# A change to a kernel

A Trainium2 kernel in raw Bass. Each change is traced through the code before it is run; then its result is given, and at the end why.

## The inputs

From the reference program:

~~~python
kernel_name = 'mk_flamingo_gated_d2_seqx_r8_cc2f31'
~~~

The reference program's inputs, by name, type and shape:

~~~text
x: float32 [4, 256, 256]
ctx_512: float32 [4, 256, 64]
g_xattn: float32 [2]
g_ffn: float32 [2]
L0_xattn_Wq: float32 [64, 64]
L0_xattn_Wk: float32 [64, 64]
L0_xattn_gamma_raw: float32 []
L0_ffn_gate_weight: float32 [8, 256]
L0_ffn_gate_up_weights: float32 [8, 352, 256]
L0_ffn_down_weights: float32 [8, 256, 176]
L0_ffn_shared_gate_up: float32 [704, 256]
L0_ffn_shared_down: float32 [256, 352]
L1_xattn_Wq: float32 [2048, 256]
L1_xattn_w_kc_q: float32 [16, 128, 192]
L1_xattn_w_kc_kv: float32 [16, 128, 64]
L1_xattn_W_qr: float32 [16, 192, 64]
L1_xattn_W_kr: float32 [16, 64, 64]
L1_xattn_Wo: float32 [256, 2048]
L1_ffn_gate_w: float32 [256, 16]
L1_ffn_expert_bias: float32 [16]
L1_ffn_shared_gate_w: float32 [256, 128]
L1_ffn_shared_up_w: float32 [256, 128]
L1_ffn_shared_down_w: float32 [128, 256]
L1_ffn_experts_gate_up: float32 [16, 256, 256]
L1_ffn_experts_down: float32 [16, 128, 256]
~~~

## The kernel

This version passes the check below. Parts that the changes do not touch are left out, as marked.

~~~python
from contextlib import ExitStack
import numpy as np
import concourse.bass as bass
from concourse import mybir
F32 = mybir.dt.float32
F32R = mybir.dt.float32r
U32 = mybir.dt.uint32
I32 = mybir.dt.int32
BF16 = mybir.dt.bfloat16
ALU = mybir.AluOpType
ACT = mybir.ActivationFunctionType
AX_X = mybir.AxisListType.X
P = 128
B, S, D = 4, 256, 256
T = B * S
NT = T // P
KD = D // P
NCH = T // 512
C = 64
# ... lines 20 to 25 left out
E1, F1 = 16, 128
NBLK = 2 * T // P + E1 - 1
NGB, NYB = 4, 4
# ... lines 29 to 39 stand in the diff
WC = 2 * 2 * P + D
PW = 2 * D + 2 * CQ + 2 * C + 2 * D
# ... lines 42 to 46 left out
def build(nc, a, out):
    with ExitStack() as ctx:
        def sb(name, shape, dt=F32):
            return ctx.enter_context(nc.sbuf_tensor(name, shape, dt))
        def sem(name):
            return ctx.enter_context(nc.semaphore(name))
        def sems(prefix, *names):
# ... lines 54 to 60 stand in the diff
        iota = sb("iota", [P, E1])
        sel0 = sb("sel0", [E0, P])
        zero = sb("zero", [P, 512], F32R)
        gates = sb("gates", [P, 5])
        tg = sb("tg", [P, 5])
        cc = sb("cc", [P, 4])
        bn = sb("bn", [P, NT, 6])
        mv = sb("mv", [P, NT, 2])
        rstd = sb("rstd", [P, NT])
        var = sb("var", [P, NT])
        root = sb("root", [P, NT])
# ... lines 72 to 77 left out
        rg_h = sb("rg_h", [P, 2, KD, E1], F32R)
        rg_l = sb("rg_l", [P, 2, KD, E1], F32R)
        bias1 = sb("bias1", [P, E1])
        sc = sb("sc", [P, NT, E1])
# ... lines 82 to 88 left out
        idx8 = sb("idx8", [P, NT, 8], U32)
# ... lines 90 to 96 stand in the diff
        raw = [sb(f"ffn_raw{i}", [P, WC]) for i in range(2)]
        wt_h = [sb(f"ffn_w_h{i}", [P, WC], F32R) for i in range(2)]
        wt_l = [sb(f"ffn_w_l{i}", [P, WC], F32R) for i in range(2)]
        silu = [sb(f"silu{i}", [P, 512]) for i in range(2)]
        hid = [sb(f"hid{i}", [P, 512]) for i in range(2)]
        hid_h = [sb(f"hid_h{i}", [P, 512], F32R) for i in range(2)]
        hid_l = [sb(f"hid_l{i}", [P, 512], F32R) for i in range(2)]
        GU = 2 * 2 * P
        with ExitStack() as st:
            def lsb(name, shape, dt=F32):
                return st.enter_context(nc.sbuf_tensor(name, shape, dt))
# ... lines 108 to 122 left out
        with ExitStack() as st:
            def lsb(name, shape, dt=F32):
                return st.enter_context(nc.sbuf_tensor(name, shape, dt))
            cosq = lsb("cosq", [P, JT, S])
            sinq = lsb("sinq", [P, JT, S])
            w_h = [lsb(f"att_w_h{i}", [P, GOFF], F32R) for i in range(2)]
# ... lines 129 to 135 stand in the diff
            rden = lsb("rden", [P, 2, 2])
# ... lines 137 to 140 left out
        with ExitStack() as st:
            def lsb(name, shape, dt=F32):
                return st.enter_context(nc.sbuf_tensor(name, shape, dt))
            cells = lsb("moe_w", [P, E1 * CELL])
            cst = lsb("route_const", [P, NCST])
            ohs = lsb("one_hots", [P, NT, 2, E1])
            chosen = lsb("chosen", [P, NT, E1], BF16)
            wts = lsb("pick_weight", [P, NT, 2])
# ... lines 149 to 170 stand in the diff
            taken = lsb("route_taken", [1, NBLK, E1])
            owner = lsb("route_owner", [1, NBLK])
            first_of = lsb("route_first", [1, NBLK])
# ... lines 174 to 187 stand in the diff
            def __init__(self, eng, name):
                self.eng, self.sem, self.n = eng, sem(name), 0
            def did(self, ins):
                self.n += 1
                ins.then_inc(self.sem, 1)
            def wait(self):
                self.eng.wait_ge(self.sem, self.n)
            def link(self, ins):
                self.did(ins)
                self.wait()
# ... lines 198 to 203 left out
        s_gact, s_rgh, s_rgl, s_zz = sem("gates_activated"), sem("router_h_ready"), sem("router_l_ready"), sem("zero_ready")
# ... lines 205 to 214 left out
        s_wh, s_wl, s_fc = sems("att", "w_h_ready", "w_l_ready", "f_ready")
        s_q, s_cs, s_rp, s_qh, s_ql = sems(
            "q", "done", "cos_sin_ready", "rope_done", "stack_h_ready",
            "stack_l_ready")
        s_sc, s_nm, s_ex, s_rd, s_tr, s_ev = sems(
            "softmax", "scores_done", "max_ready", "exp_ready", "inverse_sum_ready",
            "probs_transposed", "probsT_ready")
        s_pn = [sem(f"softmax_probs{h}_ready") for h in range(2)]
        s_av, s_c, s_y, s_xa = sems(
# ... lines 224 to 231 stand in the diff
            "moe", "x_transposed", "xT_ready", "gateup_done", "silu_ready", "hidden_ready", "hidden_transposed",
# ... lines 233 to 244 stand in the diff
                for t in range(first, first + 4) if g is None else (first + 2 * g, first + 2 * g + 1):
                    seq.did(nc.vector.bn_stats(bn[:, t, :], x[:, t, :]))
                if g == 0:
                    return
                seq.wait()
# ... lines 250 to 254 left out
            def act_root(self, act):
                assert not self.by_bits
                act.wait_ge(self.var, self.i + 1)
                nc.scalar.activation(root[:, self.tiles], var[:, self.tiles], ACT.Sqrt).then_inc(self.root, 1)
            def scale(self, dve, seq):
                self.invert(dve, seq)
                self.refine(seq)
                self.apply(seq)
# ... lines 263 to 279 left out
            def refine(self, seq):
                r, w, v = rstd[:, self.tiles], root[:, self.tiles], var[:, self.tiles]
                seq.link(nc.vector.tensor_tensor(w, r, r, ALU.mult))
                seq.link(nc.vector.tensor_tensor(w, w, v, ALU.mult))
                seq.link(nc.vector.tensor_scalar(w, w, -0.5, 1.5, ALU.mult, ALU.add))
                seq.did(nc.vector.tensor_tensor(r, r, w, ALU.mult))
            def apply(self, seq):
                seq.wait()
                for t in range(4 * self.hf, 4 * self.hf + 4):
                    ins = nc.vector.tensor_scalar(xn[:, t, :], x[:, t, :], mv[:, t, 0:1], rstd[:, t:t + 1],
# ... lines 290 to 295 stand in the diff
                return bank[self.banks[g]][:].rearrange("p (k n) -> p k n", k=KD), xT_h[:, :, cols], xT_l[:, :, cols]
            def pe_transpose(self, pe):
                for g in range(2):
                    pe.wait_ge(self.ln, 2 * self.i + g + 1)
# ... lines 300 to 306 left out
            def act_high(self, act):
                for g in range(2):
                    b, h, _ = self.views(g)
                    act.wait_ge(self.tr, 2 * self.i + g + 1)
                    nc.scalar.activation(h, b, ACT.Copy).then_inc(self.h, 1)
            def low(self, dve):
                for g in range(2):
                    b, h, lo = self.views(g)
                    dve.wait_ge(self.h, 2 * self.i + g + 1)
                    nc.vector.tensor_tensor(lo, b, h, ALU.subtract).then_inc(self.l, 1)
# ... lines 317 to 319 left out
        first_norm, later_norm = sems("l0_att_norm", *norm_steps[0:3]) + [None] * 3, sems("norm", *norm_steps)
# ... lines 321 to 335 stand in the diff
                self.norm.pe_whole(pe)
                pe.wait_ge(s_rgl, 1)
                ne, cols = self.ne, slice(self.hf * 512, (self.hf + 1) * 512)
                parts = [(xh, rh, k) for xh, rh in ((xT_h, rg_h), (xT_h, rg_l), (xT_l, rg_h)) for k in range(KD)]
                for m, (xh, rh, k) in enumerate(parts):
                    last = nc.tensor.matmul(bank[self.tbank][0:ne, :], rh[:, self.layer, k, 0:ne], xh[:, k, cols],
                                            start=(m == 0), stop=(m == len(parts) - 1))
                last.then_inc(self.lT, 1)
            def act_logits(self, act):
                act.wait_ge(self.lT, self.hf + 1)
                nc.scalar.activation(lgT[0:self.ne, :], bank[self.tbank][0:self.ne, :],
                                     ACT.Copy).then_inc(self.lTc, 1)
            def pe_turn_logits(self, pe):
                pe.wait_ge(self.lTc, self.hf + 1)
                ne = self.ne
                for t in range(4):
                    last = nc.tensor.matmul(bank[self.lbank][:, t * ne:(t + 1) * ne], lgT[0:ne, t * P:(t + 1) * P],
                                            ident[0:ne, 0:ne], start=True, stop=True, is_transpose=True)
                last.then_inc(self.logit, 1)
# ... lines 355 to 395 left out
        def rows_pe(r, pe):
            pe.wait_ge(r.cTc, r.hf + 1)
            nc.tensor.matmul(bank[6][:], sel0[:], combT[:, r.hf * 512:(r.hf + 1) * 512],
                             start=True, stop=True).then_inc(r.row, 1)
        def comb_act(r, act):
            act.wait_ge(r.cT, r.hf + 1)
            nc.scalar.activation(combT[:, r.hf * 512:(r.hf + 1) * 512], bank[r.cbank][0:E0, :],
                                 ACT.Copy).then_inc(r.cTc, 1)
# ... lines 404 to 415 stand in the diff
            for t in range(t0, t0 + 4):
                seq.did(nc.vector.max(top8[:, t, :], sel[:, t, :]))
            seq.wait()
            for t in range(t0, t0 + 4):
                seq.did(nc.vector.max_index(idx8[:, t, :], top8[:, t, :], sel[:, t, :]))
            seq.wait()
            seq.link(nc.vector.tensor_copy(idxf[:, ts, :], idx8[:, ts, 0:2]))
            io = iota[:].unsqueeze(1).broadcast_to([P, 4, E1])
            for j in range(2):
                seq.did(nc.vector.tensor_tensor(ohs[:, ts, j, :], io, idxf[:, ts, j:j + 1].broadcast_to([P, 4, E1]),
                                                ALU.is_equal))
            seq.wait()
# ... lines 428 to 434 stand in the diff
            nc.tensor.matmul(ps[:, 0:4, :], tri[:, 0:P], chosen[:, t0:t0 + 4, :], start=True, stop=False,
                             skip_group_check=True)
            for t in range(t0):
                nc.tensor.matmul(ps[:, 0:5, :], tri[:, P:2 * P], chosen[:, t:t + 1, :].broadcast_to([P, 5, E1]),
                                 start=False, stop=False, skip_group_check=True)
            for t in range(3 + hf):
                last = nc.tensor.matmul(ps[:, t + 1:4 + hf, :], tri[:, P:2 * P],
# ... lines 442 to 454 stand in the diff
            dve.wait_ge(s_cst, 16)
# ... lines 456 to 475 left out
        def owners(seq):
# ... lines 477 to 488 left out
            seq.link(nc.vector.scalar_tensor_tensor(out=row_f[:], in0=owner[:], scalar=float(T), in1=first_of[:],
                                                    op0=ALU.mult, op1=ALU.add))
            seq.did(nc.vector.tensor_scalar(row_at[:], row_f[:], float(E1 * T - P), None, ALU.min))
# ... lines 492 to 527 stand in the diff
            seq.link(nc.vector.tensor_reduce(wts[:].rearrange("p t j -> p (t j)"),
                                             smul[:].rearrange("p t j e -> p (t j) e"), AX_X, ALU.add))
            seq.link(nc.vector.tensor_reduce(wsum[:], wts[:], AX_X, ALU.add))
            seq.link(nc.vector.tensor_scalar(wsum[:], wsum[:], 1e-20, None, ALU.add))
# ... lines 532 to 539 stand in the diff
                self.weights = a[f"w_ffn{layer}"]
                self.raw_g = [sem(f"l{layer}_ffn_raw_gateup{i}_loaded") for i in range(2)]
                self.raw_d = [sem(f"l{layer}_ffn_raw_down{i}_loaded") for i in range(2)]
                (self.wgh, self.wgl, self.wdh, self.wdl, self.gu, self.silu, self.prod, self.hid, self.hh, self.hl,
                 self.down, self.acc) = sems(
# ... lines 545 to 568 left out
            def low_gateup(self, pool, st):
                b = st.b
                pool.wait_ge(self.wgh, st.k + 1)
                nc.gpsimd.tensor_tensor(wt_l[b][:, 0:GU], raw[b][:, 0:GU], wt_h[b][:, 0:GU],
                                        ALU.subtract).then_inc(self.wgl, 1)
            def low_down(self, pool, st):
                b = st.b
                pool.wait_ge(self.wdh, st.k + 1)
                nc.gpsimd.tensor_tensor(wt_l[b][:, GU:WC], raw[b][:, GU:WC], wt_h[b][:, GU:WC],
                                        ALU.subtract).then_inc(self.wdl, 1)
            def split_gateup(self, act, st):
                act.wait_ge(self.raw_g[st.b], st.loads * 16)
                nc.scalar.activation(wt_h[st.b][:, 0:GU], raw[st.b][:, 0:GU], ACT.Copy).then_inc(self.wgh, 1)
            def split_down(self, act, st):
                act.wait_ge(self.raw_d[st.b], st.loads * 16)
                nc.scalar.activation(wt_h[st.b][:, GU:WC], raw[st.b][:, GU:WC], ACT.Copy).then_inc(self.wdh, 1)
# ... lines 585 to 587 left out
            def act_high(self, act, st):
                act.wait_ge(self.hid, st.k + 1)
                nc.scalar.activation(hid_h[st.b][:], hid[st.b][:], ACT.Copy).then_inc(self.hh, 1)
            def hidden(self, dve, st):
# ... lines 592 to 599 left out
                else:
                    nc.vector.tensor_tensor(silu[b][:], silu[b][:], up[:], ALU.mult).then_inc(self.prod, 1)
                    dve.wait_ge(self.prod, st.k + (1 - NSH * (st.hf + 1)))
                    nc.vector.tensor_tensor(hid[b][:], silu[b][:], rows[:, st.hf * 512:(st.hf + 1) * 512],
                                            ALU.mult).then_inc(self.hid, 1)
            def low_on_pool(self, st):
                return self.layer == 0 and st.c < N0 - 1
            def low(self, eng, vec, st):
                eng.wait_ge(self.hh, st.k + 1)
                vec.tensor_tensor(hid_l[st.b][:], hid[st.b][:], hid_h[st.b][:],
# ... lines 610 to 619 stand in the diff
                for j in range(2):
# ... lines 621 to 623 left out
                last.then_inc(self.acc, 1)
# ... lines 625 to 636 left out
            def clear_sum(self, pe, hf):
                if hf:
                    pe.wait_ge(self.acc, hf)
# ... lines 640 to 648 stand in the diff
                    for t in range(4):
# ... lines 650 to 658 stand in the diff
                    sp.wait_ge(self.wgl, c + 1)
# ... lines 660 to 678 left out
            def first_lows(self, pool):
                self.low_gateup(pool, Step(self.n, 0))
                self.low_down(pool, Step(self.n, 0))
                self.low_gateup(pool, Step(self.n, 1))
# ... lines 683 to 695 left out
            def first_splits(self, act):
                self.split_gateup(act, Step(self.n, 0))
                self.split_down(act, Step(self.n, 0))
                self.split_gateup(act, Step(self.n, 1))
# ... lines 700 to 724 left out
        class Step:
# ... lines 726 to 733 left out
            def plus(self, d):
# ... lines 735 to 756 stand in the diff
                n = min(4, NBLK - b)
                _, got = nc.values_load_multi_w_load_instructions(
# ... lines 759 to 761 left out
            def prog_sp(self, sp):
                sp.wait_ge(s_owner, 1)
                row = {}
                for b in range(NBLK):
                    if b % 4 == 0:
                        row.update(self.values(mybir.EngineType.SP, row_at, b, E1 * T - P))
                    if b == 0:
# ... lines 769 to 774 stand in the diff
                if b >= 2:
# ... lines 776 to 795 left out
            def down(self, pe, b, cell):
                pe.wait_ge(s_mhx, b + 1)
                if b >= 2:
# ... lines 799 to 808 stand in the diff
                    if b < NBLK:
# ... lines 810 to 844 left out
            def hidden(self, dve, b):
                dve.wait_ge(s_ms, b + 1)
                if b >= 2:
# ... lines 848 to 853 stand in the diff
                    dve.wait_ge(s_mdn, b - 1)
                nc.vector.tensor_copy(hmT[b % 2][:], bank[4 + b % 2][:, 0:P]).then_inc(s_mhx, 1)
            def prog_dve(self, dve):
                for b in range(NBLK + 1):
                    if b >= 1:
# ... lines 859 to 864 stand in the diff
# ... lines 865 to 868 left out
                    for t in (2 * g, 2 * g + 1):
                        dve.wait_ge(seq.sem, seq.n - 1)
# ... lines 871 to 888 left out
        ffn1 = Ffn(1, 1, ())
        ffn0_first, ffn1_first, ffn1_second = Step(N0, 0), Step(1, 0), Step(1, 1)
# ... lines 891 to 893 left out
        HN = NT // 2
# ... lines 895 to 915 left out
        NU, LAST_SLOTS = NT, 4
        Q_LOW_AT, LAST_Q_LOW_AT = (7,), ((3,), (1,))
        TURNED, VALUES = 2, 6
# ... lines 919 to 960 left out
        def late_sum(j, b):
            at = NU // 2 * (j - (NPAIR - 2)) + b if isinstance(j, int) else 0
# ... lines 963 to 969 stand in the diff
# ... lines 970 to 984 left out
        with nc.Block() as block:
            @block.sync
            def _(sp):
# ... lines 988 to 1015 left out
                def load_attention():
                    sp.wait_ge(s_upd, B)
                    for b in range(2):
                        sp.wait_ge(s_stored[b], 16 * (NPAIR // 2 - 1))
# ... lines 1020 to 1024 left out
                for b in range(2):
# ... lines 1026 to 1033 stand in the diff
                    for b in range(2):
# ... lines 1035 to 1037 left out
                        sp.wait_ge(s_rp, ii * (4 * JT) + 2 * JT * (b + 1))
                        load_rope_folds(ii * 2 + (b + 2), b)
                        clear_slots(ii * 2 + b)
                sp.wait_ge(s_rp, NPAIR * 2 * JT)
                sp.dma_start(cst[:], a["route"]).then_inc(s_cst, 16)
                sp.dma_start(cells[:], a["w_moe1"]).then_inc(s_cell, 16)
                blocks.prog_sp(sp)
                blocks.finish_sp(sp)
# ... lines 1046 to 1052 stand in the diff
                        ts = slice(HN * hf + 2 * g, HN * hf + 2 * g + 2)
# ... lines 1054 to 1056 left out
                        nc.gpsimd.tensor_tensor(x[:, ts, :], x[:, ts, :], xn[:, ts, :], ALU.add).then_inc(s_x1, 1)
# ... lines 1058 to 1062 left out
                def low_part(i, b, m):
                    cols = slice(m * WSTEP, (m + 1) * WSTEP)
                    pool.wait_ge(s_wh, i * WPARTS + (m + 1))
                    nc.gpsimd.tensor_tensor(w_l[b][:, cols], w_raw[b][:, cols], w_h[b][:, cols],
                                            ALU.subtract).then_inc(s_wl, 1)
                def slot(n, lap):
                    m = lap.weights(n)
                    if m is not None:
                        low_part(lap.i + 1, 1 - lap.b, m)
# ... lines 1072 to 1080 stand in the diff
                def fold(i):
# ... lines 1082 to 1279 left out
                q_step(0, 0, 4)
# ... lines 1281 to 1300 stand in the diff
            @block.scalar
            def _(act):
                for c in range(NCH):
                    act.wait_ge(s_ct, c + 1)
                    nc.scalar.activation(ctxT[:, c * 512:(c + 1) * 512], bank[c][0:C, :],
                                         ACT.Copy).then_inc(s_ctc, 1)
# ... lines 1307 to 1430 left out
                ffn0.prog_act(act, {1: lambda: rows_act(route[0][0], act),
# ... lines 1432 to 1435 left out
                                    2 * N0 - 6: lambda: first_high_parts(1)},
# ... lines 1437 to 1460 stand in the diff
# ... lines 1461 to 1610 left out
                def add(j, b):
                    dve.wait_ge(s_y, j * 4 + (b + 1))
                    nc.vector.scalar_tensor_tensor(
                        out=x[:, 2 * b:2 * b + 2, :], in0=bank[sum_bank(j, b)][:].rearrange("p (t d) -> p t d", t=2),
                        scalar=tg[:, 1:2], in1=x[:, 2 * b:2 * b + 2, :],
                        op0=ALU.mult, op1=ALU.add).then_inc(s_xa, 1)
# ... lines 1617 to 1654 left out
                cos_sin(0, 5)
# ... lines 1656 to 1680 stand in the diff
                dve.wait_ge(ffn1.acc, 2)
# ... lines 1682 to 1685 left out
    return np.repeat(np.sin(f), 2, axis=-1).astype(np.float32), np.repeat(np.cos(f), 2, axis=-1).astype(np.float32)
def constants():
# ... lines 1688 to 1699 left out
    tri = np.concatenate([np.triu(np.ones((P, P), np.float32), 1), np.ones((P, P), np.float32)], axis=1)
# ... lines 1701 to 1713 stand in the diff
        "cosq": pack(cq.T), "sinq": pack(sq_m), "trigk": trigk,
    }
def layouts(v):
    g = {}
    tiles = lambda t: t.reshape(NT, P, -1).transpose(1, 0, 2)
# ... lines 1719 to 1731 left out
    down = v["L0_ffn_down_weights"].transpose(0, 2, 1).reshape(P, R0, D)
# ... lines 1733 to 1758 left out
        pr.append(np.concatenate([w for m in cut for w in m] + kr, axis=1))
# ... lines 1760 to 1773 left out
~~~

## The check

Each version is built for the chip and then run in the instruction-level simulator with its race detector on. The run must end, and the outputs must be finite and agree with the reference within bounds. A version can fail by a data race, a semaphore race, a deadlock, NaN or inf, wrong values, a read of memory that it has not written, or a refusal by the build. The simulator fills memory that was never written with NaN and refuses most reads of bytes that still belong to an earlier tile.

## Change 1, to the kernel above

~~~diff
--- before.py
+++ after.py
@@ -29,11 +29,11 @@
 CLEARS = 8
 CELL = 2 * 2 * P + D
 SKIP = 4096
-C_THR, C_TRI, C_STEP, C_SUB = 0, 8, 264, 264 + NBLK + 1
+C_THR, C_TRI, C_SUB = 0, 8, 264
 C_CAP = C_SUB + NBLK
-C_VAL = C_CAP + E1
-C_LANE = C_VAL + 32
-NCST = C_LANE + P
+C_ID = C_CAP + E1
+NCST = C_ID + 2 * NT
+XW = D + 1
 H, KH, CQ, R = 16, 128, 192, 64
 NPAIR = H // 2
 JT = 2 * CQ // P
@@ -54,7 +54,8 @@
             return [sem(f"{prefix}_{n}") for n in names]
         bank = [ctx.enter_context(nc.psum_tensor(f"bank{i}", [P, 512], F32)) for i in range(8)]
         x = sb("x", [P, NT, D])
-        xn = sb("xn", [P, NT, D])
+        xn_id = sb("xn", [P, NT, XW])
+        xn = xn_id[:, :, 0:D]
         xT_h = sb("xT_h", [P, KD, T], F32R)
         xT_l = sb("xT_l", [P, KD, T], F32R)
         ident = sb("ident", [P, P])
@@ -90,7 +91,7 @@
         idxf = sb("idxf", [P, NT, 2])
         comb = sb("comb", [P, NT, E0])
         tri = sb("route_tri", [P, 2 * P], BF16)
-        blank = sb("blank", [P, D])
+        blank = sb("blank", [P, XW])
         combT = sb("combT", [E0, T])
         lgT = sb("lgT", [E1, 512])
         rows = sb("rows", [P, T])
@@ -129,7 +130,8 @@
             w_l = [lsb(f"att_w_l{i}", [P, GOFF], F32R) for i in range(2)]
             qr = [lsb(f"qr{i}", [P, 2, 512]) for i in range(2 * JT)]
             gap = lsb("att_gap", [P, 6144 - JT * 1024])
-            fo = [lsb(f"att_f{i}", [P, D]) for i in range(2)]
+            fo = [None, lsb("att_f1", [P, D])]
+            fo[0] = lsb("att_f0", [P, D])
             qs = [[lsb(f"qs{i}_{h}", [P, T], F32R) for h in range(2)] for i in range(2)]
             negm = lsb("negm", [P, 2, 2])
             den = lsb("den", [P, 2, 2])
@@ -149,22 +151,14 @@
             wsum = lsb("pick_weight_sum", [P, NT])
             cmp_n = lsb("route_cmp", [P, E1, 8])
             nblk = lsb("route_nblk", [P, E1])
-            umul = lsb("route_umul", [P, E1, E1])
             base = lsb("route_base", [P, E1])
-            off = lsb("route_off", [P, E1])
             capv = lsb("route_capv", [P, NT, E1])
-            slotv = lsb("route_slotv", [P, NT, E1])
             smul = lsb("route_smul", [P, NT, 2, E1])
             slot_u = lsb("route_slot_at", [P, 2 * NT], U32)
             slot_of = lsb("route_slot", [P, 2 * NT])
-            reach = lsb("route_reach", [P, 2 * NT, NBLK + 1])
-            in_blk = lsb("route_in_blk", [P, 2 * NT, NBLK])
-            blk_val = lsb("route_blk_val", [P, 2 * NT, 2, NBLK], BF16)
-            blk_of = lsb("route_blk", [P, 2 * NT])
-            lane = lsb("route_lane", [P, 2 * NT])
-            spread = lsb("route_spread", [P, 2 * NT, P], BF16)
-            past = lsb("route_past", [P, NBLK])
-            rows_f = lsb("route_rows_f", [P, NBLK])
+            route_gap = lsb("route_gap", [P, 560])
+            xb = lsb("moe_xn_second", [P, NT, XW])
+            umul = lsb("route_umul", [P, E1, E1])
             rows_u = lsb("route_rows", [P, NBLK], U32)
             ends = lsb("route_ends", [1, E1])
             below = lsb("route_below", [1, NBLK, E1])
@@ -174,14 +168,14 @@
             row_f = lsb("route_row_f", [1, NBLK])
             cell_at = lsb("route_cell_at", [1, NBLK], I32)
             row_at = lsb("route_row_at", [1, NBLK], I32)
-            xg = [lsb(f"moe_x{i}", [P, D]) for i in range(NGB)]
+            xg = [lsb(f"moe_x{i}", [P, XW]) for i in range(NGB)]
             xgT = [lsb(f"moe_xT{i}", [P, KD, P]) for i in range(2)]
             sil = [lsb(f"moe_silu{i}", [P, F1]) for i in range(2)]
             hm = [lsb(f"moe_hid{i}", [P, F1]) for i in range(2)]
             hmT = [lsb(f"moe_hidT{i}", [P, P]) for i in range(2)]
             ysb = [lsb(f"moe_y{i}", [P, D]) for i in range(NYB)]
             yback = [xn, lsb("moe_back", [P, NT, D])]
-        xn2 = nc.dram_tensor("xn_slots", (E1 * T, D), F32, kind="Internal").ap()
+        xn2 = nc.dram_tensor("xn_slots", (E1 * T, XW), F32, kind="Internal").ap()
         y2 = nc.dram_tensor("y_rows", (2 * T, D), F32, kind="Internal").ap()
         folds = nc.dram_tensor("folds", (NPAIR, P, FW), F32, kind="Internal").ap()
         class Seq:
@@ -224,8 +218,8 @@
             "values", "done", "ready", "projected", "added")
         s_cst, s_cell, s_clr, s_xsc = sems(
             "moe", "route_const_loaded", "w_loaded", "slots_cleared", "x_scattered")
-        s_chosen, s_rank, s_slot, s_spread, s_rows, s_owner, s_row_of = sems(
-            "moe_route", "chosen", "ranked", "slots_ready", "spread", "rows_summed", "owner_ready", "rows_ready")
+        s_chosen, s_rank, s_slot, s_ids, s_second, s_owner, s_row_of = sems(
+            "moe_route", "chosen", "ranked", "slots_ready", "ids_ready", "second_rows_ready", "owner_ready", "row_read")
         s_xg = [sem(f"moe_x{i}_loaded") for i in range(NGB)]
         s_ysc = [sem(f"moe_y{i}_scattered") for i in range(NYB)]
         s_mt, s_mx, s_mgu, s_ms, s_mh, s_mht, s_mhx, s_mdn, s_my = sems(
@@ -233,12 +227,14 @@
             "hiddenT_ready", "down_done", "y_ready")
         s_back = [sem(f"moe_back{i}_loaded") for i in range(NT // 2)]
         s_fin = sem("moe_added")
+        s_shift = sem("norm_shift_ready")
         class Norm:
             def __init__(self, sems_of, i, hf, banks, roots):
                 self.i, self.hf, self.banks = i, hf, banks
                 self.by_bits, self.roots = roots is None, roots
                 self.var, self.root, self.ln, self.tr, self.h, self.l = sems_of
                 self.tiles = slice(4 * hf, 4 * hf + 4)
+                self.shift = s_shift
             def stats(self, seq, g=None):
                 seq.wait()
                 first = 4 * self.hf
@@ -290,6 +286,17 @@
                                                   ALU.subtract, ALU.mult)
                     if t % 2:
                         ins.then_inc(self.ln, 1)
+            def act_apply(self, act):
+                act.wait_ge(self.shift, 1)
+                for t in range(4 * self.hf, 4 * self.hf + 4):
+                    ins = nc.scalar.activation(xn[:, t, :], x[:, t, :], ACT.Identity, bias=root[:, t:t + 1],
+                                               scale=rstd[:, t:t + 1])
+                    if t % 2:
+                        ins.then_inc(self.ln, 1)
+            def shifts(self, seq):
+                seq.wait()
+                nc.vector.scalar_tensor_tensor(out=root[:, self.tiles], in0=mv[:, self.tiles, 0], scalar=-1.0,
+                                               in1=rstd[:, self.tiles], op0=ALU.mult, op1=ALU.mult).then_inc(self.shift, 1)
             def views(self, g):
                 t0 = 4 * self.hf + 2 * g
                 cols = slice(t0 * P, (t0 + 2) * P)
@@ -321,15 +328,15 @@
         n_l0att = [Norm(first_norm, hf, hf, None, hf + 1) for hf in range(2)]
         n_ffn0 = [Norm(later_norm, hf, hf, ((5, 6), (6, 7))[hf], (1, None)[hf]) for hf in range(2)]
         n_att = [Norm(later_norm, 2 + hf, hf, (6, 7), (None, 2)[hf]) for hf in range(2)]
-        n_ffn1 = [Norm(later_norm, 4 + hf, hf, (0, 1) if hf == 0 else (6, 7), 3 + hf) for hf in range(2)]
-        route_sems = [sems("l0_route", "logitsT_done", "logitsT_ready", "logits_done", "activated", "shifted", "comb_ready", "comb_transposed",
-                           "combT_ready", "rows_done", "rows_ready"),
-                      sems("l1_route", "logitsT_done", "logitsT_ready", "logits_done", "activated") + [None] * 6]
+        n_ffn1 = [Norm(later_norm, 4 + hf, hf, (0, 1) if hf == 0 else (6, 7), (3, None)[hf]) for hf in range(2)]
+        route_sems = sems("l0_route", "logitsT_done", "logitsT_ready", "logits_done", "activated", "shifted", "comb_ready",
+                          "comb_transposed", "combT_ready", "rows_done", "rows_ready")
+        s_logit1, s_sigmoid1 = sems("l1_route", "logits_done", "scores_ready")
         class Router:
             def __init__(self, layer, hf, norm, tbank, lbank, cbank=None):
                 self.layer, self.hf, self.norm, self.tbank, self.lbank, self.cbank = layer, hf, norm, tbank, lbank, cbank
                 self.ne = (E0, E1)[layer]
-                self.lT, self.lTc, self.logit, self.act, self.shift, self.comb, self.cT, self.cTc, self.row, self.rowc = route_sems[layer]
+                self.lT, self.lTc, self.logit, self.act, self.shift, self.comb, self.cT, self.cTc, self.row, self.rowc = route_sems
                 self.ts = slice(4 * hf, 4 * hf + 4)
                 self.lg = bank[lbank][:, 0:4 * self.ne].rearrange("p (t e) -> p t e", e=self.ne)
             def pe_logits(self, pe):
@@ -404,12 +411,27 @@
         def rows_act(r, act):
             act.wait_ge(r.row, r.hf + 1)
             nc.scalar.activation(rows[:, r.hf * 512:(r.hf + 1) * 512], bank[6][:], ACT.Copy).then_inc(r.rowc, 1)
-        def route1_act(r, act):
-            act.wait_ge(r.logit, r.hf + 1)
-            nc.scalar.activation(sc[:, r.ts, :], r.lg, ACT.Sigmoid).then_inc(r.act, 1)
-        def choose1(r, dve, seq):
-            ts, t0 = r.ts, 4 * r.hf
-            dve.wait_ge(r.act, r.hf + 1)
+        def logits1(hf):
+            return bank[2][:, hf * 2 * 4 * E1:(hf * 2 + 1) * 4 * E1].rearrange("p (t e) -> p t e", e=E1)
+        def logits1_pe(pe, hf):
+            norm, first = n_ffn1[hf], True
+            for n, xp, rg in ((norm.h, xT_h, rg_h), (None, xT_h, rg_l), (norm.l, xT_l, rg_h)):
+                for g in range(2):
+                    if n is not None:
+                        pe.wait_ge(n, 2 * norm.i + g + 1)
+                    for t in (2 * g, 2 * g + 1):
+                        for k in range(KD):
+                            last = nc.tensor.matmul(logits1(hf)[:, t, :], xp[:, k, (4 * hf + t) * P:(4 * hf + t + 1) * P],
+                                                    rg[:, 1, k, :], start=first, stop=xp is xT_l and k == KD - 1,
+                                                    skip_group_check=True)
+                            first = False
+            last.then_inc(s_logit1, 1)
+        def route1_act(act, hf):
+            act.wait_ge(s_logit1, hf + 1)
+            nc.scalar.activation(sc[:, 4 * hf:4 * hf + 4, :], logits1(hf), ACT.Sigmoid).then_inc(s_sigmoid1, 1)
+        def choose1(hf, dve, seq):
+            ts, t0 = slice(4 * hf, 4 * hf + 4), 4 * hf
+            dve.wait_ge(s_sigmoid1, hf + 1)
             dve.wait_ge(s_rg, 48)
             seq.link(nc.vector.tensor_tensor(sel[:, ts, :], sc[:, ts, :],
                                              bias1[:].unsqueeze(1).broadcast_to([P, 4, E1]), ALU.add))
@@ -428,7 +450,7 @@
             nc.vector.tensor_tensor(chosen[:, ts, :], ohs[:, ts, 0, :], ohs[:, ts, 1, :],
                                     ALU.add).then_inc(s_chosen, 1)
         ranks = [bank[2][:, 4 * E1:8 * E1].rearrange("p (t e) -> p t e", e=E1),
-                 bank[7][:, 0:5 * E1].rearrange("p (t e) -> p t e", e=E1)]
+                 bank[2][:, 12 * E1:17 * E1].rearrange("p (t e) -> p t e", e=E1)]
         def rank_pe(pe, hf):
             pe.wait_ge(s_chosen, hf + 1)
             ps, t0 = ranks[hf], 4 * hf
@@ -442,13 +464,6 @@
                                         chosen[:, t0 + t:t0 + t + 1, :].broadcast_to([P, 3 + hf - t, E1]),
                                         start=False, stop=(t == 2 + hf), skip_group_check=True)
             last.then_inc(s_rank, 1)
-        def rows_pe1(pe):
-            pe.wait_ge(s_spread, 1)
-            for c in range(2 * NT):
-                last = nc.tensor.matmul(bank[6][:, 0:2 * NBLK], spread[:, c, :],
-                                        blk_val[:, c, :, :].rearrange("p v b -> p (v b)"),
-                                        start=(c == 0), stop=(c == 2 * NT - 1))
-            last.then_inc(s_rows, 1)
         def slots(dve, seq, hf):
             ts = slice(4 * hf, 4 * hf + 4)
             dve.wait_ge(s_rank, hf + 1)
@@ -492,36 +507,6 @@
             seq.link(nc.vector.tensor_scalar(cell_at[:], owner[:], float(E1 - 1), float(CELL), ALU.min,
                                              ALU.mult))
             nc.vector.tensor_copy(owner[:], row_f[:]).then_inc(s_owner, 1)
-        def place(dve, seq):
-            seq.link(nc.vector.scalar_tensor_tensor(out=off[:], in0=base[:], scalar=float(P),
-                                                    in1=cst[:, C_CAP:C_CAP + E1], op0=ALU.mult, op1=ALU.subtract))
-            seq.link(nc.vector.tensor_tensor(slotv[:], capv[:], off[:].unsqueeze(1).broadcast_to([P, NT, E1]),
-                                             ALU.add))
-            seq.link(nc.vector.tensor_tensor(smul[:], ohs[:], slotv[:].unsqueeze(2).broadcast_to([P, NT, 2, E1]),
-                                             ALU.mult))
-            seq.link(nc.vector.tensor_reduce(slot_of[:], smul[:].rearrange("p t j e -> p (t j) e"), AX_X, ALU.add))
-            seq.link(nc.vector.tensor_tensor(
-                reach[:], slot_of[:].unsqueeze(2).broadcast_to([P, 2 * NT, NBLK + 1]),
-                cst[:, C_STEP:C_STEP + NBLK + 1].unsqueeze(1).broadcast_to([P, 2 * NT, NBLK + 1]), ALU.is_ge))
-            seq.did(nc.vector.tensor_reduce(blk_of[:], reach[:, :, 1:NBLK + 1], AX_X, ALU.add))
-            seq.link(nc.vector.tensor_tensor(in_blk[:], reach[:, :, 0:NBLK], reach[:, :, 1:NBLK + 1],
-                                             ALU.subtract))
-            seq.did(nc.vector.tensor_tensor(
-                blk_val[:], in_blk[:].unsqueeze(2).broadcast_to([P, 2 * NT, 2, NBLK]),
-                cst[:, C_VAL:C_VAL + 4 * NT].rearrange("p (c v) -> p c v", v=2).unsqueeze(3).broadcast_to(
-                    [P, 2 * NT, 2, NBLK]), ALU.mult))
-            seq.link(nc.vector.scalar_tensor_tensor(out=lane[:], in0=blk_of[:], scalar=-float(P), in1=slot_of[:],
-                                                    op0=ALU.mult, op1=ALU.add))
-            nc.vector.tensor_tensor(
-                spread[:], cst[:, C_LANE:C_LANE + P].unsqueeze(1).broadcast_to([P, 2 * NT, P]),
-                lane[:].unsqueeze(2).broadcast_to([P, 2 * NT, P]), ALU.is_equal).then_inc(s_spread, 1)
-        def rows_of(dve, seq):
-            hi, lo = bank[6][:, 0:NBLK], bank[6][:, NBLK:2 * NBLK]
-            dve.wait_ge(s_rows, 1)
-            seq.did(nc.vector.tensor_scalar(past[:], lo, 0.0, float(SKIP), ALU.is_equal, ALU.mult))
-            seq.link(nc.vector.tensor_scalar(rows_f[:], hi, float(P), -1.0, ALU.mult, ALU.add))
-            seq.link(nc.vector.tensor_tensor(rows_f[:], rows_f[:], lo, ALU.add))
-            nc.vector.tensor_tensor(rows_u[:], rows_f[:], past[:], ALU.add).then_inc(s_row_of, 1)
         def pick_weights(seq):
             seq.link(nc.vector.tensor_tensor(smul[:], ohs[:], sc[:].unsqueeze(2).broadcast_to([P, NT, 2, E1]),
                                              ALU.mult))
@@ -532,8 +517,7 @@
             seq.link(nc.vector.reciprocal(wsum[:], wsum[:]))
             seq.link(nc.vector.tensor_scalar(wsum[:], wsum[:], tg[:, 3:4], None, ALU.mult))
             seq.link(nc.vector.tensor_tensor(wts[:], wts[:], wsum[:].unsqueeze(2).broadcast_to([P, NT, 2]), ALU.mult))
-        route = [[Router(0, 0, n_ffn0[0], 5, 6, 7), Router(0, 1, n_ffn0[1], 7, 6, 7)],
-                 [Router(1, 0, n_ffn1[0], 1, 2), Router(1, 1, n_ffn1[1], 7, 6)]]
+        route = [[Router(0, 0, n_ffn0[0], 5, 6, 7), Router(0, 1, n_ffn0[1], 7, 6, 7)]]
         class Ffn:
             def __init__(self, layer, n, loops):
                 self.layer, self.n, self.loops = layer, n, loops
@@ -610,10 +594,11 @@
                                         ALU.subtract).then_inc(self.hl, 1)
             def add(self, dve, st):
                 dve.wait_ge(self.down, st.k + 1)
-                for t in range(4):
+                for j in range(2):
+                    t = 4 * st.hf + 2 * j
                     last = nc.vector.scalar_tensor_tensor(
-                        out=x[:, 4 * st.hf + t, :], in0=bank[4 + t // 2][:, (t % 2) * D:(t % 2 + 1) * D],
-                        scalar=tg[:, 3:4], in1=x[:, 4 * st.hf + t, :], op0=ALU.mult, op1=ALU.add)
+                        out=x[:, t:t + 2, :], in0=bank[4 + j][:].rearrange("p (t d) -> p t d", t=2),
+                        scalar=tg[:, 3:4], in1=x[:, t:t + 2, :], op0=ALU.mult, op1=ALU.add)
                 last.then_inc(self.acc, 1)
             def add_sum(self, dve, hf):
                 dve.wait_ge(self.down, self.n * (hf + 1))
@@ -640,9 +625,16 @@
                 for j in range(2):
                     nc.tensor.matmul(bank[4 + j][:], zero[:, 0:P], zero[:], start=True, stop=False,
                                      skip_group_check=True)
+            def pe_down_whole(self, pe, st):
+                if st.k:
+                    pe.wait_ge(self.acc, st.k)
+                pe.wait_ge(self.hid, st.k + 1)
+                for t in range(4):
+                    last = nc.tensor.matmul(bank[4 + t // 2][:, (t % 2) * D:(t % 2 + 1) * D],
+                                            hid[st.b][:, t * P:(t + 1) * P], raw[st.b][:, GU:WC],
+                                            start=(t % 2 == 0), stop=True, skip_group_check=True)
+                last.then_inc(self.down, 1)
             def pe_down(self, pe, st):
-                if self.layer == 1 and (st.loop or st.k):
-                    pe.wait_ge(self.acc, st.k)
                 pe.wait_ge(self.wdl, st.k + 1)
                 for hp, wps in ((hid_h, (wt_h, wt_l)), (hid_l, (wt_h,))):
                     pe.wait_ge(self.hh if hp is hid_h else self.hl, st.k + 1)
@@ -650,9 +642,7 @@
                         for wp in wps:
                             last = nc.tensor.matmul(bank[4 + t // 2][:, (t % 2) * D:(t % 2 + 1) * D],
                                                     hp[st.b][:, t * P:(t + 1) * P], wp[st.b][:, GU:WC],
-                                                    start=(self.layer == 1 and t % 2 == 0 and hp is hid_h
-                                                           and wp is wt_h),
-                                                    stop=(hp is hid_l), skip_group_check=True)
+                                                    start=False, stop=(hp is hid_l), skip_group_check=True)
                 last.then_inc(self.down, 1)
             def prog_sp(self, sp, hooks):
                 for c in range(2):
@@ -735,22 +725,29 @@
                 return Step(self.n, self.c + d, self.ii)
         class Blocks:
             def place(self, pool, hf):
-                pool.wait_ge(s_clr, 16 * CLEARS)
+                if hf == 0:
+                    pool.wait_ge(s_clr, 16 * CLEARS)
+                    pool.wait_ge(s_cst, 16)
+                    for rows_j, j in ((xn_id, 0), (xb, 1)):
+                        nc.gpsimd.tensor_copy(rows_j[:, :, D:XW],
+                                              cst[:, C_ID + j * NT:C_ID + (j + 1) * NT].unsqueeze(2)).then_inc(s_ids, 1)
+                    pool.wait_ge(s_ids, 2)
+                pool.wait_ge(s_second, 2 * hf + 2)
                 pool.wait_ge(s_slot, hf + 1)
                 for t in range(4 * hf, 4 * hf + 4):
                     for c in (2 * t, 2 * t + 1):
                         nc.gpsimd.indirect_dma_start(
-                            xn2, bass.IndirectOffsetOnAxis(ap=slot_u[:, c:c + 1], axis=0), xn[:, t, :], None,
+                            xn2, bass.IndirectOffsetOnAxis(ap=slot_u[:, c:c + 1], axis=0), (xn_id, xb)[c % 2][:, t, :], None,
                             bounds_check=E1 * T - 1, oob_is_err=False).then_inc(s_xsc, 16)
             def scatter(self, pool, b):
                 pool.wait_ge(s_my, b + 1)
+                pool.wait_ge(s_row_of, b + 1)
                 nc.gpsimd.indirect_dma_start(
                     y2, bass.IndirectOffsetOnAxis(ap=rows_u[:, b:b + 1], axis=0), ysb[b % NYB][:], None,
                     bounds_check=2 * T - 1, oob_is_err=False).then_inc(s_ysc[b % NYB], 16)
             def prog_pool(self, pool):
                 self.place(pool, 0)
                 self.place(pool, 1)
-                pool.wait_ge(s_row_of, 1)
                 for b in range(NBLK):
                     self.scatter(pool, b)
             def values(self, eng, at, b, top):
@@ -769,6 +766,7 @@
                         sp.wait_ge(s_xsc, 16 * 2 * NT)
                     if b >= NGB:
                         sp.wait_ge(s_mt, b - NGB + 1)
+                        sp.wait_ge(s_row_of, b - NGB + 1)
                     sp.dma_start(xg[b % NGB][:], xn2[bass.ds(row[b], P), :]).then_inc(s_xg[b % NGB], 16)
             def turn(self, pe, b):
                 pe.wait_ge(s_xg[b % NGB], 16 * (b // NGB + 1))
@@ -799,10 +797,16 @@
                     pe.wait_ge(s_my, b - 1)
                 nc.tensor.matmul(bank[6 + b % 2][:, 0:D], hmT[b % 2][:], cells[:, bass.ds(cell + GU, D)],
                                  start=True, stop=True).then_inc(s_mdn, 1)
+            def warm(self, pe):
+                for n in range(11, 2 * NT + 1):
+                    pe.wait_ge(s_xsc, 16 * n)
+                    for _ in range(4):
+                        nc.tensor.matmul(bank[7][:], zero[:, 0:P], zero[:], start=True, stop=True)
             def prog_pe(self, pe):
                 pe.wait_ge(s_cell, 16)
                 pe.wait_ge(s_owner, 1)
                 cell = self.values(mybir.EngineType.PE, cell_at, 0, (E1 - 1) * CELL)
+                self.warm(pe)
                 self.turn(pe, 0)
                 self.turn(pe, 1)
                 for b in range(NBLK + 2):
@@ -848,6 +852,9 @@
                     dve.wait_ge(s_mht, b - 1)
                 nc.vector.tensor_tensor(hm[b % 2][:], sil[b % 2][:], bank[2 + b % 2][:, F1:2 * F1],
                                         ALU.mult).then_inc(s_mh, 1)
+            def row(self, dve, b):
+                dve.wait_ge(s_xg[b % NGB], 16 * (b // NGB + 1))
+                nc.vector.tensor_copy(rows_u[:, b:b + 1], xg[b % NGB][:, D:XW]).then_inc(s_row_of, 1)
             def hidden_turned(self, dve, b):
                 dve.wait_ge(s_mht, b + 1)
                 if b >= 2:
@@ -859,6 +866,7 @@
                         self.hidden_turned(dve, b - 1)
                     if b < NBLK:
                         self.hidden(dve, b)
+                        self.row(dve, b)
             def combine(self, dve, seq):
                 for g in range(NT // 2):
                     dve.wait_ge(s_back[g], 32)
@@ -963,7 +971,7 @@
             return (0, 1, 1, 1, 1, 1, 1, 3)[at] if at > 0 else 0
         def sum_bank(j, b):
             at = NU // 2 * (j - (NPAIR - 2)) + b if isinstance(j, int) else 0
-            return (3, 0, 3, 0, 3, 0, 3, 2)[at] if at > 0 else 3
+            return (3, 0, 3, 0, 3, 0, 3, 4)[at] if at > 0 else 3
         def bank_of(i, n):
             return FIRST_BANKS.get((i, n), n % 2) if isinstance(i, int) else n % 2
         def run_laps(slot, eng, last):
@@ -1026,8 +1034,8 @@
                     sp.sem_inc(s_g[b], 16)
                 def clear_slots(i):
                     sp.dma_start(xn2.rearrange("(c p n) d -> c p n d", c=CLEARS, p=P)[i],
-                                 blank[:].unsqueeze(1).broadcast_to([P, E1 * T // P // CLEARS, D])).then_inc(s_clr, 16)
-                sp.wait_ge(s_zz, 2)
+                                 blank[:].unsqueeze(1).broadcast_to([P, E1 * T // P // CLEARS, XW])).then_inc(s_clr, 16)
+                sp.wait_ge(s_zz, 3)
                 for i in range(NPAIR - 2, CLEARS):
                     clear_slots(i)
                 with sp.Fori(0, (NPAIR - 2) // 2) as ii:
@@ -1046,7 +1054,8 @@
             @block.gpsimd
             def _(pool):
                 nc.gpsimd.memset(hid[0][:], 0.0).then_inc(s_zz, 1)
-                nc.gpsimd.memset(blank[:], 0.0).then_inc(s_zz, 1)
+                nc.gpsimd.memset(blank[:, 0:D], 0.0).then_inc(s_zz, 1)
+                nc.gpsimd.memset(blank[:, D:XW], float(SKIP)).then_inc(s_zz, 1)
                 def add_norm(hf):
                     for g in range(2):
                         pool.wait_ge(n_l0att[hf].ln, 2 * hf + g + 1)
@@ -1072,9 +1081,9 @@
                 pool.wait_ge(ffn0.hl, 1)
                 ffn0.prog_pool(pool, {N0 + 6: lambda: low_part(0, 0, 0), N0 + 7: lambda: low_part(0, 0, 1),
                                       2 * N0 - 5: lambda: low_part(1, 1, 0), 2 * N0 - 4: lambda: low_part(1, 1, 1)})
-                ffn1.first_lows(pool)
+                for st in (ffn1_first, ffn1_second):
+                    ffn1.low_gateup(pool, st)
                 run_laps(slot, pool, {})
-                ffn1.low_down(pool, ffn1_second)
                 blocks.prog_pool(pool)
             @block.tensor
             def _(pe):
@@ -1281,20 +1290,19 @@
                 rope_step(0, 0, 1, 0)
                 q_step(0, 0, 5)
                 pe.wait_ge(s_cs, 10)
-                run_laps(slot, pe, {3: lambda: n_ffn1[0].pe_transpose(pe)})
-                route[1][0].pe_logits(pe)
-                route[1][0].pe_turn_logits(pe)
+                run_laps(slot, pe, {})
+                n_ffn1[0].pe_transpose(pe)
+                logits1_pe(pe, 0)
                 ffn1.gateup(pe, ffn1_first)
+                rank_pe(pe, 0)
                 n_ffn1[1].pe_transpose(pe)
-                rank_pe(pe, 0)
-                route[1][1].pe_logits(pe)
-                route[1][1].pe_turn_logits(pe)
+                logits1_pe(pe, 1)
                 pe.wait_ge(s_slot, 1)
                 rank_pe(pe, 1)
+                ffn1.pe_down_whole(pe, ffn1_first)
+                pe.wait_ge(s_owner, 1)
                 ffn1.gateup(pe, ffn1_second)
-                ffn1.pe_down(pe, ffn1_first)
-                rows_pe1(pe)
-                ffn1.pe_down(pe, ffn1_second)
+                ffn1.pe_down_whole(pe, ffn1_second)
                 pe.wait_ge(ffn1.hid, 2)
                 pe.wait_ge(ffn1.acc, 2)
                 blocks.prog_pe(pe)
@@ -1437,24 +1445,32 @@
                               {0: lambda: comb_act(route[0][0], act), N0 + 2: second_rows})
                 def split_first_tile():
                     act.wait_ge(ffn0.down, 2 * N0)
-                    ffn1.first_splits(act)
-                    ffn1.split_down(act, ffn1_second)
+                    for st in (ffn1_first, ffn1_second):
+                        ffn1.split_gateup(act, st)
                 act.sem_inc(s_ev, 1)
                 act.sem_inc(s_c, 1)
                 n_att[1].act_root(act)
                 n_att[1].act_high(act)
                 split_first_tile()
                 q_high(0, 0, 0)
-                run_laps(slot, act, {2: lambda: n_ffn1[0].act_root(act), 3: lambda: n_ffn1[0].act_high(act)})
-                n_ffn1[1].act_root(act)
-                route[1][0].act_logits(act)
-                route1_act(route[1][0], act)
+                def table(func):
+                    nc.scalar.activation(root[:, 0:1], tg[:, 0:1], func)
+                def second_rows_copy(hf):
+                    for g in range(2):
+                        ts = slice(4 * hf + 2 * g, 4 * hf + 2 * g + 2)
+                        act.wait_ge(n_ffn1[hf].ln, 2 * n_ffn1[hf].i + g + 1)
+                        nc.scalar.activation(xb[:, ts, 0:D], xn[:, ts, :], ACT.Copy).then_inc(s_second, 1)
+                run_laps(slot, act, {})
+                n_ffn1[0].act_root(act)
+                n_ffn1[0].act_high(act)
+                second_rows_copy(0)
+                route1_act(act, 0)
+                n_ffn1[1].act_apply(act)
                 n_ffn1[1].act_high(act)
-                route[1][1].act_logits(act)
-                route1_act(route[1][1], act)
+                second_rows_copy(1)
+                route1_act(act, 1)
                 for k in (ffn1_first, ffn1_second):
                     ffn1.act_silu(act, k)
-                    ffn1.act_high(act, k)
                 blocks.prog_act(act)
             @block.vector
             def _(dve):
@@ -1656,25 +1672,23 @@
                 def norm_for_ffn():
                     dve.wait_ge(s_xa, (NPAIR - 1) * B + 3)
                     n_ffn1[0].stats(seq)
-                run_laps(slot, dve, {1: norm_for_ffn, 2: lambda: n_ffn1[0].scale(dve, seq), 3: lambda: n_ffn1[0].low(dve)})
+                run_laps(slot, dve, {1: norm_for_ffn, 3: lambda: n_ffn1[0].scale(dve, seq)})
+                n_ffn1[0].low(dve)
                 dve.wait_ge(s_xa, NPAIR * B + 1)
-                dve.wait_ge(s_rp, NPAIR * 2 * JT)
                 n_ffn1[1].stats(seq)
-                n_ffn1[1].scale(dve, seq)
-                choose1(route[1][0], dve, seq)
+                choose1(0, dve, seq)
+                n_ffn1[1].invert(dve, seq)
+                slots(dve, seq, 0)
+                n_ffn1[1].refine(seq)
+                n_ffn1[1].shifts(seq)
                 n_ffn1[1].low(dve)
-                slots(dve, seq, 0)
-                choose1(route[1][1], dve, seq)
+                choose1(1, dve, seq)
                 slots(dve, seq, 1)
                 compact(dve, seq)
+                owners(seq)
                 ffn1.hidden(dve, ffn1_first)
-                owners(seq)
-                ffn1.low(dve, nc.vector, ffn1_first)
-                place(dve, seq)
+                ffn1.add(dve, ffn1_first)
                 ffn1.hidden(dve, ffn1_second)
-                ffn1.add(dve, ffn1_first)
-                rows_of(dve, seq)
-                ffn1.low(dve, nc.vector, ffn1_second)
                 ffn1.add(dve, ffn1_second)
                 pick_weights(seq)
                 blocks.prog_dve(dve)
@@ -1701,13 +1715,9 @@
     cst = np.zeros((P, NCST), np.float32)
     cst[:, C_THR:C_THR + 8] = np.arange(8) * P
     cst[:, C_TRI:C_TRI + E1 * E1] = np.tril(np.ones((E1, E1), np.float32), -1).reshape(1, -1)
-    cst[:, C_STEP:C_STEP + NBLK + 1] = np.arange(NBLK + 1) * P
     cst[:, C_SUB:C_SUB + NBLK] = np.arange(NBLK)
     cst[:, C_CAP:C_CAP + E1] = np.arange(E1) * T
-    t, j = np.arange(2 * NT) // 2, np.arange(2 * NT) % 2
-    cst[:, C_VAL:C_VAL + 4 * NT:2] = NT * j + t
-    cst[:, C_VAL + 1:C_VAL + 4 * NT:2] = 1 + np.arange(P)[:, None]
-    cst[:, C_LANE:C_LANE + P] = np.arange(P)
+    cst[:, C_ID:C_ID + 2 * NT] = np.arange(P)[:, None] + P * np.arange(2 * NT)[None, :]
     return {
         "tri": tri, "route": cst,
         "ident": np.eye(P, dtype=np.float32), "iota": np.arange(E1, dtype=np.float32), "sel0": sel0,
~~~

### Trace

1. Hunks in order.
- Constants: C_STEP, C_VAL and C_LANE go, C_ID arrives, XW = 257.
- Tiles: `xn_id` [P, NT, 257] with `xn` as its first 256 columns; `blank` is 257 wide; `fo[1]` is placed before `fo[0]`.
- MoE stack: spread tiles removed, `route_gap` and `xb` added, `umul` moved, `xg` and `xn2` widened.
- Semaphores: s_ids, s_second and s_shift added; s_row_of now counts per block.
- Norm: `act_apply`, `shifts`; n_ffn1[1] uses bits.
- Router 1: `logits1_pe`, all in bank 2; ranks[1] moves from bank 7 to bank 2.
- `place` and `rows_of` on DVE and `rows_pe1` removed.
- Ffn: `add` in two instructions; `pe_down_whole` reads `hid` and `raw`; the layer-1 branch of `pe_down` goes.
- Blocks: ids written and scattered, `warm`, `row`, an extra SP wait.
- sum_bank's last entry goes from 2 to 4; clears are wider; s_zz reaches 3.
- Engine programs reordered: Pool and ACT lose `low_down` and `split_down` for ffn1.
- Host constants follow.

2. Ids. `cst[:, C_ID + c]` is p + 128c. Choice j, tile t takes c = 8j + t, so id = 1024j + 128t + p, a row of `y2` (2048 rows). The old rows were 128(8j + t) - 1 + (1 + p), the same. An empty slot holds 4096, above bounds_check 2047, so it is skipped. NBLK = 16 + 15 = 31, C_CAP = 295, C_ID = 311, NCST = 327. The values agree.

3. Clears. E1*T = 16384 = 8 * 128 * 16; destination and source are both [128, 16, 257]. `blank` is written by two memsets, and with `hid[0]` this makes three increments; SP waits for 3. Every byte is written first.

4. Are the id columns ready before the scatter? Pool waits for 16 on s_cst, issues two copies, then waits `s_ids, 2`. `xb` data comes from ACT, two increments per half, and Pool waits 2 and then 4. `(xn_id, xb)[c % 2]` gives j = 0 and j = 1. The sources are complete.

5. What lies under `xb`? With 32-byte rounding: cells 49152, cst 1312, then 1024, 256, 64, 32, 512, 64, 64, 512, 1024, 64, 64 and the gap of 2240 put `xb` at 56384. Attention places `fo[1]` at 43008 + 16*GOFF, and GOFF is defined in omitted lines, so the overlap cannot be formed exactly. ACT's bulk write comes after `act_high(0)`, which waits for PE transposes issued after all laps; the Trainium skill's TensorE page states that matmuls complete in program order, so PE's lap reads precede it. Pool's eight id columns are ordered only by s_cst, s_clr and Pool's own laps, whose last lines are omitted. This remains open.

6. Norm second half. `shifts` writes -mean*rstd into root after `seq.wait()`, following the last refine read. `act_apply` waits s_shift, and ACT computes scale*in + bias, so the formula agrees. ln: DVE reaches 10 for i = 4, and ACT adds 11 and 12. ACT has already waited for transposes that required ln at 10, so the increments are ordered.

7. Bank 2. logits(0) columns 0 to 63, ranks[0] 64 to 127, logits(1) 128 to 191, ranks[1] 192 to 271. Each group has one start, and the previous group is finished when the next starts. Bits of the whole bank are cleared each time, so tiles without start overwrite on their first pass and add afterwards; tile 4 of ranks[1] also starts clear. rank_pe(0) waits s_chosen, which follows ACT's read of logits(0). logits1_pe(1) needs the second norm, after slots(0) has read the ranks. rank_pe(1) waits s_chosen 2, after ACT's read. `gateup(second)` waits s_owner, after slots(1). These close.

8. Is there a cycle after the laps? PE logits 0, ACT sigmoid 0, DVE choose 0, PE rank 0, DVE slots 0 and shifts, ACT apply, PE transpose 1, ACT high 1, DVE low 1, PE logits 1, ACT sigmoid 1, DVE choose 1, PE rank 1, DVE slots 1, owners and hidden first, PE down first, DVE add first, PE gateup second, DVE hidden second, PE down second. Each waits only for an earlier item. DVE's hook at 3 waits for `act_root`, now after ACT's laps; the hook's position within a slot is omitted.

9. Block loop. `row(0)` reads `xg[0][:, 256]` and raises s_row_of to 1; SP load 4 waits s_mt 1 and s_row_of 1. At b = 30, SP waits for 27. Scatter b waits b + 1. `hidden(b)` needs turns at most two ahead, and those loads need rows already read. This closes.

10. `pe_down_whole` reads `raw[st.b][:, GU:WC]` as moving operand. Who orders the load of those bytes before it? The columns have their own semaphore, `raw_d`, separate from `raw_g`. Its printed consumer is `act.wait_ge(self.raw_d[st.b], st.loads * 16)` inside `split_down`. The passing version called that for both ffn1 steps, and PE then came through `wdh`, Pool's `low_down`, and `pe.wait_ge(self.wdl, st.k + 1)`. The new ACT code is `ffn1.split_gateup(act, st)` only, and Pool runs `ffn1.low_gateup` only.

11. Following the new waits. For st.k = 0, PE waits only `self.hid, 1`. That comes from DVE hidden, fed by silu, fed by gateup, fed by `wgh` and `wgl`, fed by `raw_g`. For st.k = 1, acc 1 and hid 2 are added, and neither is a wait on `raw_d`. Could finishing `raw_g`, or later SP loads, imply it? The Trainium skill's DMA page says completion is not FIFO per issuing engine and only the full count means that all data landed. No printed line makes PE wait for `raw_d`. The load is probably long finished in time, yet PE does not wait for its own count.

12. `warm`. `pe.wait_ge(s_xsc, 16 * n)` for n = 11 to 16, while 16 scatters may be in flight on one semaphore. A count of 176 can be met by mixed increments of several DMAs. The warm matmuls read only `zero` and write bank 7, whose norm reads ended before logits 1, so no data depends on the intermediate waits. The 256 wait is exact. This is a possible semaphore complaint, met later than step 11.

13. `Ffn.add`: [P, 2, 256] from bank 4 + j with t = 4hf + 2j covers the same cells. `warm` and `pe_down_whole` use legal operands: fp32 with fp32, and F32R with F32R.

14. Weighing. Ids, bank 2, the block loop and the post-lap order close. The missing `raw_d` wait is on every schedule and comes first, at the first `pe_down_whole`; the shared s_xsc waits come after it. The open parts are omitted lines of the loader and the laps, and how strictly queue order is judged. The forecast is a data race between the load of ffn1's down weights and PE's read.

Verdict before the run: it fails with a data race (chance of passing: 42 in 100).

### Result

The version failed with a semaphore race.

~~~text
SemaphoreRace: PE (I-3616) waits for semaphore $166 moe_x_scattered >= 176, which can be met by Pool (I-822) (incremented it to 16), Pool (I-825) (incremented it to 32), Pool (I-828) (incremented it to 48), Pool (I-831) (incremented it to 64), Pool (I-834) (incremented it to 80), Pool (I-837) (incremented it to 96), Pool (I-840) (incremented it to 112), Pool (I-843) (incremented it to 128), Pool (I-848) (incremented it to 144), Pool (I-851) (incremented it to 160), Pool (I-854) (incremented it to 176) and also by Pool (I-837) (incremented it to 96), Pool (I-840) (incremented it to 112), Pool (I-843) (incremented it to 128), Pool (I-848) (incremented it to 144), Pool (I-851) (incremented it to 160), Pool (I-854) (incremented it to 176), Pool (I-857) (incremented it to 192), Pool (I-860) (incremented it to 208), Pool (I-863) (incremented it to 224), Pool (I-866) (incremented it to 240), Po
~~~

## Trying a fix

Step 12 found this fault: the new `warm` waits on `s_xsc` (semaphore $166) for 176, its first count at n = 11, while Pool's 16 scatters share that semaphore; the cut message lists two sets of increments that meet it. Step 11's missing `raw_d` edge is mended as well.

~~~diff
--- before.py
+++ after.py
@@ -627,4 +627,5 @@
                                      skip_group_check=True)
             def pe_down_whole(self, pe, st):
+                pe.wait_ge(self.raw_d[st.b], st.loads * 16)
                 if st.k:
                     pe.wait_ge(self.acc, st.k)
@@ -800,5 +801,4 @@
             def warm(self, pe):
                 for n in range(11, 2 * NT + 1):
-                    pe.wait_ge(s_xsc, 16 * n)
                     for _ in range(4):
                         nc.tensor.matmul(bank[7][:], zero[:, 0:P], zero[:], start=True, stop=True)
~~~

Without the partial-count waits, only SP waits on `s_xsc`, for all 256. The 24 matmuls stay, read `zero` and write bank 7, whose norm readers `logits1_pe` already awaited. The `raw_d` wait repeats the count that `split_down` used, so it should be met. No semaphore or byte is added. The risk is a later fault in the block loop, or one hidden in left-out lines such as those of the laps; it weighs less than the closed edges. Chance of passing: 77 in 100.

The patched version passed the check.

The run confirms the version without the partial waits; it was not run on a chip. The patch cures the fault, but gives up the pacing: the 24 matmuls may end before the last scatters land. "Step 11's missing `raw_d` edge" rests on left-out lines of `hidden`, which may hold that wait. The added wait was not tested alone, so its need is unproven and it may be redundant.

## Why change 1 failed

Different increments must not be able to meet one wait. The rule is the check's; the Trainium skill's DMA page gives the reason, that DMAs in flight on one semaphore can fill each other's count. Before the change the printed wait was SP's, for the full 256. A chip would probably lose nothing (not run): the warm output in bank 7 goes unread until `down` overwrites it with `start=True`.

The trace in hindsight. Step 12 reached the cause, then let "no data depends on the intermediate waits" reduce it to "a possible semaphore complaint". The check fails a wait that different increments can meet, whatever depends on it.

Step 14 ranked the `raw_d` suspicion of steps 10 and 11 above it as "on every schedule". The failing run reported no data race there, although PE reaches both `pe_down_whole` calls before `warm`. The patched version adds the `raw_d` wait, so its pass does not settle the point. Step 11 took its chain through `self.hid`, but the printed part of `hidden` shows only an `else:` branch that multiplies by `rows`. What DVE waits for before raising `hid` for layer 1 was assumed, so the claim should have stayed open.

To carry over. When a change adds a wait for part of a semaphore's total, look at every increment that the wait does not count: if one is ordered neither after the wait nor after the increments that the wait counts, and different increments can then meet the wait, the check fails, even when the wait only paces harmless work. Here `place` issues its scatters without waiting for any earlier one to land, so nothing printed orders the last five after the first eleven or after PE's wait for 176.
